# A change to a kernel

A Trainium2 kernel in raw Bass. Each change is traced through the code before it is run; then its result is given, and at the end why.

## The inputs

From the reference program:

~~~python
kernel_name = 'mk_macaron_d1_jaxref_r2_974712'
_drawn_inputs = setup_inputs
def setup_inputs(seed: int=0):
    np.random.seed(seed)
    _w = jnp.asarray
    def _L0_attn_setup():
        import jax, jax.numpy as jnp
        import numpy as np
        B, S, DIM, H = (2, 1024, 512, 16)
        D = DIM // H
        def _xavier(key, shape):
            a = float(np.sqrt(6.0 / (shape[0] + shape[1])))
            return jax.random.uniform(key, shape, minval=-a, maxval=a, dtype=jnp.float32)
        def _split_heads(t):
            b, s, _ = t.shape
            return t.reshape(b, s, H, D).transpose(0, 2, 1, 3).reshape(b * H, s, D)
        key = jax.random.key(seed)
        ks = jax.random.split(key, 8)
        x = jax.random.normal(ks[0], (B, S, DIM), dtype=jnp.float32)
        Wq = _xavier(ks[1], (DIM, DIM))
        Wk = _xavier(ks[2], (DIM, DIM))
        Wv = _xavier(ks[3], (DIM, DIM))
        Wo = _xavier(ks[4], (DIM, DIM))
        bq = jax.random.normal(ks[5], (DIM,), dtype=jnp.float32) * 0.02
        bk = jax.random.normal(ks[6], (DIM,), dtype=jnp.float32) * 0.02
        bv = jax.random.normal(ks[7], (DIM,), dtype=jnp.float32) * 0.02
        bo = jnp.zeros((DIM,), dtype=jnp.float32)
        return {'x': x, 'Wq': Wq, 'bq': bq, 'Wk': Wk, 'bk': bk, 'Wv': Wv, 'bv': bv, 'Wo': Wo, 'bo': bo}
    _L0_attn_in = _L0_attn_setup()
    def _L0_ffn_setup():
        import jax, jax.numpy as jnp
        import numpy as np
        B, S, D, E, H, K = (64, 1024, 512, 32, 2048, 8)
        key = jax.random.key(seed)
        k0, k1, k2, k3 = jax.random.split(key, 4)
        x = jax.random.normal(k0, (B, S, D), jnp.float32)
        gate_w = jax.random.normal(k1, (E, D), jnp.float32) * (1.0 / np.sqrt(D))
        gate_b = jnp.zeros((E,), jnp.float32)
        w1 = jax.random.normal(k2, (E, D + 1, H), jnp.float32) * (1.0 / np.sqrt(D + 1))
        w2 = jax.random.normal(k3, (E, H + 1, D), jnp.float32) * (1.0 / np.sqrt(H + 1))
        return {'x': x, 'gate_w': gate_w, 'gate_b': gate_b, 'w1': w1, 'w2': w2}
    _L0_ffn_in = _L0_ffn_setup()
    _d = {'L0_attn_x': _L0_attn_in['x'], 'L0_attn_Wq': _L0_attn_in['Wq'], 'L0_attn_bq': _L0_attn_in['bq'], 'L0_attn_Wk': _L0_attn_in['Wk'], 'L0_attn_bk': _L0_attn_in['bk'], 'L0_attn_Wv': _L0_attn_in['Wv'], 'L0_attn_bv': _L0_attn_in['bv'], 'L0_attn_Wo': _L0_attn_in['Wo'], 'L0_attn_bo': _L0_attn_in['bo'], 'L0_ffn_gate_w': _L0_ffn_in['gate_w'], 'L0_ffn_gate_b': _L0_ffn_in['gate_b'], 'L0_ffn_w1': _L0_ffn_in['w1'], 'L0_ffn_w2': _L0_ffn_in['w2']}
    _x0 = _d['L0_attn_x']
    _d['L0_attn_x'] = jax.random.normal(jax.random.fold_in(jax.random.key(seed), 1), (8, 1024, 512), dtype=_x0.dtype)
    del _x0
    return _d
def setup_inputs(seed=0):
    import zlib
    import numpy as np
    out = dict(_drawn_inputs(seed))
    spreads = {'L0_attn_bo': (0.0, 0.1), 'L0_ffn_gate_b': (0.0, 2.0)}
    factors = {'L0_attn_bq': 64.0, 'L0_attn_bk': 64.0, 'L0_attn_bv': 2.881}
    for name, (base, spread) in spreads.items():
        noise = np.random.default_rng([zlib.crc32(name.encode()), seed]).standard_normal(out[name].shape)
        drawn = base * np.exp(spread * noise) if base else spread * noise
        out[name] = jnp.asarray(drawn.astype(out[name].dtype))
    for name, factor in factors.items():
        out[name] = (out[name] * factor).astype(out[name].dtype)
    return out
~~~

## The kernel

This version passes the check below. Parts that the changes do not touch are left out, as marked.

~~~python
import concourse.bass as bass
from concourse import mybir
from contextlib import ExitStack
class Engine:
    def __init__(self, eng):
        self.eng, self.met = eng, {}
    def wait_ge(self, sem, value):
        if value > self.met.get(id(sem), 0):
            self.eng.wait_ge(sem, value)
            self.met[id(sem)] = value
    def dma_start(self, out, in_):
        return self.eng.dma_start(out, in_)
def macaron_block(nc, x, Wq, bq, Wk, bk, Wv, bv, Wo, bo, gate_w, gate_b, w1, w2, b2, out):
    F = mybir.dt.float32
# ... lines 15 to 17 left out
    AX = mybir.AxisListType
    B, S, D, E, H = 8, 1024, 512, 32, 2048
    NT = B * S // 128
# ... lines 21 to 27 stand in the diff
    xs = x.rearrange("b (c p) d -> (b c) p d", p=128)
    x2s = xmd.rearrange("(n p) d -> n p d", p=128)
# ... lines 30 to 32 left out
    with ctx:
        SIZE = 57040
        CUT = 38272
        big = ctx.enter_context(nc.sbuf_tensor("big", [128, CUT], F))
        big2 = ctx.enter_context(nc.sbuf_tensor("big2", [128, SIZE - CUT], F))
        base = nc.sbuf_base - 4 * SIZE
        ps = ctx.enter_context(nc.psum_tensor("ps", [128, 8, 512], F))
# ... lines 40 to 48 left out
        SLOT = 4096
        w_at = 4 * SLOT
        xg_at = w_at + 3 * SLOT
        a = Area(xg_at + SLOT)
        m_at = a.at
        M = [a.take(2048).rearrange("p (h t) -> p h t", h=2) for _ in range(2)]
# ... lines 55 to 58 left out
        b_at = a.at
        B1, B2 = a.take(512), a.take(512)
        IDN, TRI = a.take(128), a.take(128)
# ... lines 62 to 64 left out
        BK, BO = a.take(512), a.take(512)
        sm_at = a.at
        SM = a.take(384)
        wo_at = a.at
        WO = a.take(2048).rearrange("p (k n) -> p k n", k=4)
        os_at = a.at
        OS = [a.take(512) for _ in range(8)]
# ... lines 72 to 80 left out
        MT = a.take(256).rearrange("p (c e) -> p c e", c=8)
        assert a.at <= SIZE
        def at(p, n):
            t = Area(p)
            return t.take(n)
# ... lines 86 to 108 left out
        PB, X1 = [], []
        for _ in range(2):
            PB += [s.take(1536).rearrange("p (u n) -> p u n", u=3) for _ in range(2)]
            X1 += [s.take(512) for _ in range(2)]
        ST = s.take(2048).rearrange("p (r n) -> p r n", r=4)
        XT3A = [s.take(512).rearrange("p (k t) -> p k t", k=4) for _ in range(2)]
# ... lines 115 to 120 stand in the diff
        KV = [n3.take(128) for _ in range(2)]
        XT3 = [n3.take(512).rearrange("p (k t) -> p k t", k=4) for _ in range(2)]
        XT3 += XT3A
        assert n3.at <= oc_at + 2048
        PR = B1
        BS = [at(oc_at + 1536, 512), BO]
        B1T = B1.rearrange("p (k e) -> p k e", e=32)
        g1 = Area(oc_at)
# ... lines 129 to 135 stand in the diff
            xg_at, xg_at + 2048, *range(w_at, xg_at, 2048), os_at, os_at + 2048, *range(2 * SLOT, w_at, 2048))]
        NX4 = len(XLA)
        TILES = [[XLA[n // 4][:, n % 4, :] for n in range(4 * NX4)], XN3]
        XS = [at(wo_at + XW * i, XW) for i in range(11)] + [at(xs_at + XW * i, XW) for i in range(5)]
        PICK, RANK = M[0][:, 0, :], M[0][:, 1, :]
        XB = [M[0][:, h, 0:XW] for h in range(2)]
        WB2 = [M[0][:, h, 576:608] for h in range(2)]
# ... lines 143 to 148 left out
        RS = [SM[:, 52 + i:53 + i] for i in range(4)]
        NHALF = SM[:, 56:57]
        GB = SM[:, 57:58]
        HALF = SM[:, 58:59]
        T8 = SM[:, 64:72]
# ... lines 154 to 159 left out
        MVG = [SM[:, 256 + 8 * i:264 + 8 * i].rearrange("p (t m) -> p t m", m=2) for i in range(4)]
        VEG, RSG = ([SM[:, p + 4 * i:p + 4 + 4 * i] for i in range(4)] for p in (288, 304))
        NMG = [SM[:, 320 + 4 * i:324 + 4 * i] for i in range(4)]
        STD = SM[:, 160:224]
# ... lines 164 to 167 left out
        NONE = SM[:, 240:248]
        LATER = SM[:, 256:384]
# ... lines 170 to 175 stand in the diff
        SQ1 = [SM[:, 22 + 8 * i:23 + 8 * i] for i in range(2)]
        NG = NT // 4
# ... lines 178 to 182 left out
        d_xg, d_ring, d_wst = sems("d_xg", 7), sems("d_ring", 8), sems("d_wst", 2)
        d_ring += [d_wst[0], d_wst[1], d_xg[1], d_xg[2]]
        d_xts, d_xgl, d_pst = sems("d_xts", 3), sems("d_xgl", 2), sems("d_pst", 2)
        d_os, d_ms, d_pb = sems("d_os", 2), sems("d_ms", 2), sems("d_pb", 4)
        d_x1, d_x2 = sems("d_x1", 4), sems("d_x2", 2)
        d_mt, d_pick, d_fs = sem("d_mt"), sems("d_pick", 2), sem("d_fs")
# ... lines 189 to 191 left out
        d_x0 = sems("d_x0", 3)
        s_bst4, s_bag4, s_ve4, s_std, s_rs4, s_nm4, s_nma, s_nmp, s_nmd, s_tp4, s_xt4, s_lg4, s_L4 = (sem(n) for n in (
            "s_bst4", "s_bag4", "s_ve4", "s_std", "s_rs4", "s_nm4", "s_nma", "s_nmp", "s_nmd", "s_tp4", "s_xt4",
            "s_lg4", "s_L4"))
        s_top, s_exp, s_rsum, s_wt, s_mtr, s_mt, s_mtok, s_pr3, s_mend, s_mg = (
# ... lines 197 to 201 left out
        s_wth, s_wtl, s_bo, s_bo2, s_xsh, s_xsl, s_pu, s_pea, s_ped = (sem(n) for n in (
            "s_wth", "s_wtl", "s_bo", "s_bo2", "s_xsh", "s_xsl", "s_pu", "s_pea", "s_ped"))
        s_oc, s_ocT, s_och, s_ocl, s_ow, s_os = (sem(n) for n in (
            "s_oc", "s_ocT", "s_och", "s_ocl", "s_ow", "s_os"))
        s_c, s_x1, s_tk, s_tqv, s_x1sq, s_x1ve, s_x1rs, s_x1b = (sem(n) for n in (
            "s_c", "s_x1", "s_tk", "s_tqv", "s_x1sq", "s_x1ve", "s_x1rs", "s_x1b"))
        s_eb, s_qb, s_qe, s_ke, s_v, s_ktT, s_kt, s_qtT, s_qt, s_S, s_st, s_av, s_at = (sem(n) for n in (
            "s_eb", "s_qb", "s_qe", "s_ke", "s_v", "s_ktT", "s_kt", "s_qtT", "s_qt", "s_S", "s_st", "s_av", "s_at"))
# ... lines 210 to 212 left out
            "s_upto", "s_pr", "s_red", "s_rcp", "s_qn", "s_kv", "s_kva", "s_nm"))
# ... lines 214 to 219 stand in the diff
            n = g - 4 * E
# ... lines 221 to 223 left out
        before, last = {}, {}
        for g in range(8 * E):
# ... lines 226 to 230 left out
        ROUNDS = [(0, 2), (2, 4), (4, 6), (6, 7), (7, 8)]
        NR = len(ROUNDS)
# ... lines 233 to 259 left out
        def mm(o, l, r, start, stop):
            return nc.tensor.matmul(o, l, r, start=start, stop=stop, skip_group_check=True)
# ... lines 262 to 265 left out
        def tt(o, p, q, op):
            return nc.vector.tensor_tensor(o, p, q, op)
# ... lines 268 to 280 left out
        def select_pool(pool):
            pool.wait_ge(s_ht0, 4)
            nc.gpsimd.memset(SEL, 0.0).then_inc(s_selc, 1)
            for q in range(4):
                for v in range(4):
                    pool.wait_ge(s_selc, 1 + 4 * q + v)
                    nc.gpsimd.affine_select(out=SEL[:, 0:284], in_=SEL[:, 0:284], compare_op=ALU.not_equal, fill=1.0,
                                            base=28 + v - 1024 * q - 256 * v, pattern=[[-1, 284]],
                                            channel_multiplier=32).then_inc(s_selc, 1)
# ... lines 290 to 299 left out
        def keybias_pool(pool):
            pool.wait_ge(d_bias, 16 * 11)
            pool.wait_ge(s_rs4, NG)
            nc.gpsimd.tensor_tensor(BK, BK, BQ, ALU.add).then_inc(s_bk, 1)
        def consts_act(act):
            act.wait_ge(s_cst, 7)
            nc.scalar.copy(UPTO, TRI).then_inc(s_tri, 1)
            nc.scalar.activation(AFTER, TRI, ACT.Identity, scale=-1.0, bias=1.0).then_inc(s_tri, 1)
        def topk_max(dve, e):
            R_ = quad(e % 8)
            dve.wait_ge(s_L3, 8 * (e - 8) + 8)
            nc.vector.max(T8[R_, :], L[1][R_, :]).then_inc(s_top, 1)
# ... lines 312 to 317 stand in the diff
            R_, b = quad(e % 8), e % 8
            W = M[1][R_, b // 4, :]
            dve.wait_ge(s_top, 4 * (NR + b) + 2)
            nc.vector.tensor_scalar(W, W, LOWEST, None, ALU.is_equal).then_inc(s_top, 1)
        def topk_exp(act, e):
            R_ = quad(e % 8)
            act.wait_ge(s_top, 4 * (NR + e - 8) + 3)
            nc.scalar.activation(L[1][R_, :], L[1][R_, :], ACT.Exp, bias=NMX[R_, :], accum_out=SUM[R_, :]).then_inc(s_exp, 1)
        def topk_weights(dve, e):
            R_, b = quad(e % 8), e % 8
            W = M[1][R_, b // 4, :]
# ... lines 329 to 337 left out
        def round_dve(dve, r):
            R_, half = rows(r)
# ... lines 340 to 352 left out
        def round_weights(dve, r):
            R_, half = rows(r)
            W = M[0][R_, half, :]
# ... lines 356 to 361 left out
        def merge_transpose_pe(pe, e, k):
            b, m = e % 8, e // 8
            q = 32 * (b % 4)
            if m:
                pe.wait_ge(s_wt, NR + b + 1)
            else:
                pe.wait_ge(s_wt, round_of[b] + 1)
            for c in range(8):
                t = nc.tensor.transpose(ps[:, k, 32 * c:32 * c + 32],
                                        M[m][q:q + 32, b // 4, 128 * c:128 * c + 128], IDN[q:q + 32, q:q + 32])
# ... lines 372 to 385 stand in the diff
                    t = mm(ps[32 * c:32 * c + 32, k, :], W[:, 4 * h + c, :],
                           TILES[m][(8 * b + 4 * h + c) % len(TILES[m])], h == 0, h == 1)
            t.then_inc(s_mtok, 1)
        def merge_tokens_act(act, e, k):
            act.wait_ge(s_mtok, e + 1)
            act.wait_ge(s_mend, e)
            nc.scalar.copy(PR3[e // 8], ps[:, k, :]).then_inc(s_pr3, 1)
# ... lines 393 to 573 left out
        def gate_pool(pool):
            pool.wait_ge(s_cst, 7)
            for g in range(NG):
                X, MV_, RS_ = XLA[g % NX4], MVG[g % 4], RSG[g % 4]
# ... lines 578 to 587 left out
        def load_chunk(sp, g):
            e, part = (g // 4) % E, g % 4
            slot = slot_of(g)
            if part < 2:
                src = w1[e, 0:512, :].rearrange("(p k) n -> p k n", k=4)[:, 2 * part:2 * part + 2, :]
            else:
                src = w2[e, part - 2].rearrange("p (j n) -> p j n", j=2)
            if before[g] is not None:
                sp.wait_ge(s_used, before[g] + 1)
            a, b = PIECES[slot]
            if g == 8 * E - 1:
                sp.dma_start(piece(g, 0), src[:, 0, :]).then_inc(d_ring[slot], 16)
                sp.dma_start(piece(g, 1), src[:, 1, :]).then_inc(d_gw, 16)
            elif b == a + 2048:
                sp.dma_start(at(a, SLOT).rearrange("p (k n) -> p k n", k=2), src).then_inc(d_ring[slot], 16)
            else:
                for k in range(2):
                    sp.dma_start(piece(g, k), src[:, k, :]).then_inc(d_ring[slot], 16)
# ... lines 606 to 633 left out
        def experts_sp(sp, p):
            if p == 0:
                load_weight(sp, 2)
                load_output_weight(sp)
                sp.wait_ge(s_mtok, 6)
                load_chunk(sp, 2)
                sp.wait_ge(s_mtok, 7)
                load_chunk(sp, 3)
                load_xg(sp, 0)
                load_xg(sp, 1)
            for e in range(E):
                for g in range(4 * E * p + 4 * e, 4 * E * p + 4 * e + 4):
# ... lines 646 to 651 stand in the diff
                    load_xg(sp, e // 2 + 1)
        def experts_pe(pe, p):
            pe.wait_ge(s_mg, 8 * p + 8)
            for e in range(E):
                x, g = E * p + e, 4 * (E * p + e)
# ... lines 657 to 749 left out
        def experts_dve(dve, p):
            dve.wait_ge(s_btT, p + 1)
            nc.vector.tensor_copy(B1, ps[:, 1, :]).then_inc(s_bt, 1)
            for e in range(E):
# ... lines 754 to 760 left out
                tt(HG[e % 2][:, 0:128].rearrange("p (k c) -> p k c", c=8),
                   ps[:, 1, :].rearrange("p (k c) -> p k c", c=32)[:, :, 0:8],
                   B1T[:, :, e:e + 1].broadcast_to([128, 16, 8]), ALU.add).then_inc(s_hb, 1)
                if p == 0 and e == 0:
                    weight_low_dve(dve, 2)
                    bias_dve(dve)
                    split_dve(dve, 0)
# ... lines 768 to 773 stand in the diff
                    late_dve(dve)
# ... lines 775 to 778 left out
                if p == 1 and e == LAST:
                    dve.wait_ge(s_sel, 16)
                    dve.wait_ge(d_b2, 128)
                    for h in range(2):
                        tt(O[:, h, :], ps[:, 6 + h, :], B2, ALU.add).then_inc(s_o, 1)
# ... lines 784 to 893 left out
        def outer_act(act, v):
            act.wait_ge(s_ow, v + 1)
            nc.scalar.copy(OW[v], ps[:, v % 2, :]).then_inc(s_os, 1)
        def outer_sp(sp, b):
            h = b // 4
            sp.wait_ge(s_o, 2)
            sp.wait_ge(d_pst[h], 16 * (NT // 2))
            sp.dma_start(OS[b][96:128, :], O[quad(b), h, :]).then_inc(d_os[h], 16)
            for u in range(3):
                sp.wait_ge(s_os, 3 * h + u + 1)
# ... lines 904 to 912 stand in the diff
                    sp.dma_start(MS[b % 2][32 * u:32 * u + 32, :], M[0][quad(b), b // 4, :]).then_inc(d_ms[b % 2], 16)
            sp.wait_ge(s_used, 4 * E - 2)
# ... lines 915 to 918 left out
            sp.wait_ge(s_used, 4 * E - 1)
# ... lines 920 to 927 left out
            sp.wait_ge(d_pst[0], 16 * (NT // 2))
            sp.wait_ge(d_pst[1], 16 * (NT // 2 - 1))
            for b in range(4):
                sp.dma_start(OS[b][96:128, :], O[quad(b), 0, :]).then_inc(d_os[0], 16)
            for u in range(3):
                sp.wait_ge(s_os, u + 1)
                for b in range(4):
                    sp.dma_start(OS[b][32 * u:32 * u + 32, :], OW[u][quad(b), :]).then_inc(d_os[0], 16)
# ... lines 936 to 945 stand in the diff
                if 0 <= n - 1 < NT:
                    sp.wait_ge(s_x2, n)
                    sp.dma_start(x2s[n - 1][:, 0:D], X2).then_inc(d_x2[(n - 1) % 2], 16)
                    sp.dma_start(outs[n - 1], X2).then_inc(d_x2[(n - 1) % 2], 16)
                if n >= 13 and (n - 13) % 8 == 0 and n < NT:
                    store_mt(sp, (n - 13) // 8)
# ... lines 952 to 964 stand in the diff
            sp.wait_ge(s_av, NT)
            sp.wait_ge(s_op, NT)
            load_chunk(sp, 4 * E + 6)
            sp.wait_ge(s_x2, NT)
            load_chunk(sp, 4 * E + 7)
# ... lines 970 to 983 left out
        def attention_pe(pe):
# ... lines 985 to 989 left out
            def state_pe(m):
                if m % 8 < 7:
# ... lines 992 to 996 left out
                    for g in range(4):
                        for r in range(4):
                            at_ = 128 * g + 32 * r
# ... lines 1000 to 1005 stand in the diff
            outer_pe(pe, 0)
# ... lines 1007 to 1011 left out
            for n in range(-2, NT + 8):
                live = 0 <= n < NT
                c, i = n % 8, n % 4
                if live:
# ... lines 1016 to 1023 stand in the diff
                            t = mm(ps[:, 4 + r, 128 * g:128 * g + 128], h4(KT)[R_, g, :], h4(QT)[R_, g, :], True, True)
# ... lines 1025 to 1061 left out
                if live:
                    pe.wait_ge(s_at, n)
                    pe.wait_ge(s_kva, kvs(n + 1))
                    if c:
                        for g in range(4):
                            for r in range(4):
                                R_ = slice(32 * r, 32 * r + 32)
# ... lines 1069 to 1071 left out
                    pe.wait_ge(s_st, n + 1)
                    for g in range(4):
                        for r in range(4):
                            o = ps[32 * r:32 * r + 32, 3, 128 * g:128 * g + 128]
                            t = mm(o, PB[i][:, 2, 128 * g + 32 * r:128 * g + 32 * r + 32],
                                   h4(ST[:, r, :])[:, g, :], c == 0, True)
                    t.then_inc(s_av, 1)
# ... lines 1079 to 1096 stand in the diff
                m = n + 1
                if 0 <= m < NT:
# ... lines 1099 to 1104 left out
                    transpose4(0, PB[m % 4][:, 1, :]).then_inc(s_ktT, 1)
                    if m % 8 < 7:
                        pe.wait_ge(s_pr, m + 1)
                        mm(ps[:, 2, :], AFTER, KH, False, False)
                        mm(ps[:, 2, :], AFTER, KL, False, False).then_inc(s_after, 1)
                    pe.wait_ge(s_qn, m + 1)
# ... lines 1111 to 1116 stand in the diff
                    pe.wait_ge(s_ath, n + 1)
                    for g in range(4):
                        mm(ps[:, 0, :], h4(ATH)[:, g, :], WOH[:, g, :], g == 0, False)
                        mm(ps[:, 0, :], h4(ATH)[:, g, :], WOL[:, g, :], False, False)
        def attention_act(act):
# ... lines 1122 to 1128 left out
            act.wait_ge(d_x0[1], 32)
            nc.scalar.copy(WOH, WO).then_inc(s_woh, 1)
            for v in range(1, 5):
                outer_act(act, v)
            for n in range(-2, NT + 8):
                live = 0 <= n < NT
                nxt = 0 <= n + 1 < NT
                m, c = n + 1, n % 8
# ... lines 1137 to 1144 stand in the diff
                    store_act(act, NT - 1)
                if live:
                    act.wait_ge(s_qtT, n + 1)
                    act.wait_ge(s_av, n)
                    nc.scalar.copy(QT, ps[:, 1, :]).then_inc(s_qt, 1)
                if 0 <= n - 2 < NT:
                    t = n - 2
                    act.wait_ge(s_nm, t + 1)
                    if t == 5:
                        act.wait_ge(d_os[1], 16 * 16)
                    if t >= NX:
                        act.wait_ge(s_mtok, 8 + (t - NX) // 8 + 1)
# ... lines 1157 to 1164 stand in the diff
                    act.wait_ge(s_wol, 1)
# ... lines 1166 to 1174 stand in the diff
                    act.wait_ge(s_g3T, n - 1)
                    act.wait_ge(s_lg3, (n - 2) // 4)
                    nc.scalar.copy(XT3[(n - 2) % 4], ps[:, 1, :].rearrange("p (k t) -> p k t", k=4)).then_inc(s_xt3, 1)
                if nxt:
                    nc.scalar.activation(PB[m % 4][:, 2, :], PB[m % 4][:, 2, :], ACT.Identity,
                                         scale=RS[m % 2]).then_inc(s_v, 1)
                if n >= 12 and c == 4:
                    merge_transpose_act(act, 8 + (n - 12) // 8, 1)
                if 0 <= n - 1 < NT:
# ... lines 1184 to 1186 left out
                    nc.scalar.activation(ps[:, 0, :], X2, ACT.Square, bias=SX2[t % 2], scale=-float(D),
                                         accum_out=SQ2[t % 2]).then_inc(s_x2sq, 1)
# ... lines 1189 to 1210 left out
        def attention_dve(dve):
# ... lines 1212 to 1233 left out
            for n in range(-2, NT + 8):
# ... lines 1235 to 1267 left out
                if live and n + 1 < NT:
# ... lines 1269 to 1283 stand in the diff
                    topk_mask(dve, 8 + (n - 10) // 8)
                if n >= 9 and c == 1:
                    topk_max(dve, 8 + (n - 9) // 8)
        def attention_pool(pool):
            pool.wait_ge(s_bo2, 1)
            pool.wait_ge(s_eb, 1)
            for n in range(-2, NT + 1):
# ... lines 1291 to 1318 left out
                if m < NT:
                    j = m % 4
                    pool.wait_ge(s_x1sq, m + 1)
                    pool.wait_ge(s_atl, n + 1)
                    pool.wait_ge(s_qn, n + 2)
                    nc.gpsimd.tensor_scalar(VE[m % 2], SQ1[m % 2], 1.0 / D ** 3, EPS, ALU.mult,
                                            ALU.add).then_inc(s_x1ve, 1)
                    pool.wait_ge(s_x1ve, m + 1)
# ... lines 1327 to 1342 stand in the diff
            pool.wait_ge(s_rank, 1)
            nc.gpsimd.memset(LATER, 1.0).then_inc(s_rank, 1)
            pool.wait_ge(s_rank, 2)
            nc.gpsimd.affine_select(out=LATER, in_=LATER, compare_op=ALU.is_ge, fill=0.0, base=-1,
                                    pattern=[[-1, 128]], channel_multiplier=1).then_inc(s_rank, 1)
# ... lines 1348 to 1350 left out
            for h in range(2):
# ... lines 1352 to 1357 stand in the diff
                                    ALU.add).then_inc(s_own, 1)
            dve.wait_ge(s_own, 1)
            nc.vector.tensor_reduce(LATE, LATE4, AX.X, ALU.add).then_inc(s_own, 1)
            dve.wait_ge(s_own, 2)
            for h in range(2):
# ... lines 1363 to 1369 stand in the diff
            nc.vector.tensor_scalar(PICK, M[1][:, h, :], 0.0, None, ALU.not_equal).then_inc(s_own, 1)
        def rank_pe(pe, h):
            pe.wait_ge(s_rank, 14)
            pe.wait_ge(s_own, 4 + 8 * h + 1)
            for i in range(2):
                t = mm(ps[:, 2 + i, :], LATER, PICK[:, 512 * i:512 * i + 512], True, True)
# ... lines 1376 to 1394 left out
        def gather_pool(pool):
# ... lines 1396 to 1400 left out
            for i in range(16):
                pool.wait_ge(s_own, 4 + 8 * (i // 8) + 7)
                nc.gpsimd.indirect_dma_start(
                    out=XS[i], out_offset=None, in_=xmd,
                    in_offset=bass.IndirectOffsetOnAxis(ap=IDX[:, i:i + 1], axis=0),
                    bounds_check=B * S - 1, oob_is_err=False).then_inc(d_pick[i // 8], 16)
            pool.wait_ge(d_last[1], 16 * 6 + 16 * 2)
            for h in range(2):
                nc.gpsimd.indirect_dma_start(
                    out=XB[h], out_offset=None, in_=xmd,
                    in_offset=bass.IndirectOffsetOnAxis(ap=IDXB[:, h:h + 1], axis=0),
                    bounds_check=B * S - 1, oob_is_err=False).then_inc(d_fs, 16)
        def last_rows_sp(sp):
            sp.wait_ge(s_own, 20)
            for h in range(2):
                for q in range(4):
                    r = 128 * h + 32 * q
                    sp.dma_start(lastd[r:r + 32, :].rearrange("(e j) a -> e (j a)", j=8),
                                 IDX[32 * q + LAST:32 * q + E, 8 * h:8 * h + 8]).then_inc(d_last[0], 16)
            sp.wait_ge(d_last[0], 16 + 16 * 8)
# ... lines 1421 to 1427 stand in the diff
            pe.wait_ge(s_twt, 16)
            pe.wait_ge(s_o, 4)
            pe.wait_ge(s_fout, i - 1)
            for q in range(4):
                R_ = slice(32 * q, 32 * q + 32)
                t = mm(ps[R_, 2 + i % 2, :], WT[i][R_, :], O[R_, h, :], True, True)
            t.then_inc(s_fin, 1)
        def final_dve(dve, i):
            dve.wait_ge(s_fin, i + 1)
# ... lines 1437 to 1443 stand in the diff
            pe.wait_ge(s_twt, 18)
            pe.wait_ge(s_fout, 16)
            for h in range(2):
                pe.wait_ge(s_o, 5 + h)
                for q in range(4):
                    R_ = slice(32 * q, 32 * q + 32)
                    t = mm(ps[R_, 2 + h, :], WB2[h][R_, :], O[R_, h, :], True, True)
# ... lines 1451 to 1456 left out
        def final_pool(pool):
            pool.wait_ge(s_own, 20)
            for i in range(16):
                pool.wait_ge(s_fout, i + 1)
                if i == EARLY:
                    pool.wait_ge(d_ring[slot_of(8 * E - 1)], landed[8 * E - 1])
                nc.gpsimd.indirect_dma_start(
                    out=outr, out_offset=bass.IndirectOffsetOnAxis(ap=IDXA[:, i:i + 1], axis=0),
                    in_=XS[i][:, 0:D], in_offset=None,
                    bounds_check=B * S - 1, oob_is_err=False).then_inc(d_fs, 16)
            for h in range(2):
                pool.wait_ge(s_fout, 17 + h)
                nc.gpsimd.indirect_dma_start(
# ... lines 1470 to 1476 stand in the diff
            sp = Engine(eng)
# ... lines 1478 to 1482 left out
        def _(eng):
            pool = Engine(eng)
            consts_pool(pool)
            gate_pool(pool)
# ... lines 1487 to 1492 stand in the diff
            gather_pool(pool)
# ... lines 1494 to 1544 left out
~~~

## The check

Each version is built for the chip and then run in the instruction-level simulator with its race detector on. The run must end, and the outputs must be finite and agree with the reference within bounds. A version can fail by a data race, a semaphore race, a deadlock, NaN or inf, wrong values, a read of memory that it has not written, or a refusal by the build. The simulator fills memory that was never written with NaN and refuses most reads of bytes that still belong to an earlier tile. The race detector takes semaphore waits and drains, with what follows from them, as order. Queue order serves between TensorE's matmuls and transposes, except in the row-tile case below; on another engine it does not order a compute instruction's write after an earlier compute instruction's read, whatever the distance. It also counts as data races, when nothing orders them, two engines on one PSUM bank and 32-partition quadrant, reads included; two matmuls from different row tiles of one tiling mode into one bank and quadrant; and two Pool instructions in which different Q7 cores both read or both write the same 16 partitions, the cores being counted from each operand's start partition. A wait on an engine's compute instruction covers its earlier compute instructions. Most reads of SBUF or PSUM bytes last written under another tensor's name are refused, padding included.

## Change 1, to the kernel above

~~~diff
--- before.py
+++ after.py
@@ -21,7 +21,13 @@
     LOWEST = -3.4028234663852886e38
     EPS = 1e-5
     xtd = nc.dram_tensor("xt_scratch", (B * S // 512, 128, 4, 512), F).ap()
-    pd = nc.dram_tensor("p_scratch", (NT, 128, 3, D), F).ap()
+    XP = 4 * D + E
+    rowd = [nc.dram_tensor(f"p_weight_x_scratch{b}", (S, XP), F).ap() for b in range(B)]
+    prow = [rowd[n // 8][128 * (n % 8):128 * (n % 8) + 128] for n in range(NT)]
+    pd = [r[:, 0:3 * D].rearrange("p (u d) -> p u d", u=3) for r in prow]
+    wd = [r[:, 3 * D:3 * D + E].rearrange("(c p) e -> p c e", p=128) for r in rowd]
+    x1d = [r[:, 3 * D + E:XP] for r in prow]
+    idxd = nc.dram_tensor("row_scratch", (2, 128, 8), mybir.dt.uint32).ap()
     XW = D + E
     xmd = nc.dram_tensor("x2_weight_scratch", (B * S, XW), F).ap()
     lastd = nc.dram_tensor("last_scratch", (256, 1), mybir.dt.uint32).ap()
@@ -115,6 +121,11 @@
         L = [at(xs_at, 1024), s.take(1024)]
         MS = [at(xg_at + 2048 + 1024 * i, 1024) for i in range(2)]
         assert s.at == 4 * SLOT
+        TILED = 2
+        G = [at(w_at + 2 * SLOT - 64 + XP * i, XP) for i in range(2)]
+        GWT = [at(os_at + 128 * i, 128) for i in range(2)]
+        MTK = [at(m_at + 2048 + 256 * b, 256).rearrange("p (c e) -> p c e", c=8) for b in range(8)]
+        RANK1, POS = at(b_at - 1024, 1024), at(os_at, 1024)
         n3 = Area(hid_at)
         NX = 13
         XN3 = [n3.take(512) for _ in range(NX)]
@@ -129,7 +140,6 @@
         g1.take(512)
         PR3 = [g1.take(512), B2]
         BQ = g1.take(512)
-        MT2 = [MT, B1[:, 0:256].rearrange("p (c e) -> p c e", c=8)]
         LE = at(xs_at + 1024, 1024)
         XT4 = [at(p, 2048).rearrange("p (k t) -> p k t", k=4) for p in (wo_at, hid_at, ht_at)]
         XLA = [at(p, 2048).rearrange("p (t d) -> p t d", t=4) for p in (
@@ -170,6 +180,8 @@
         IDX = nc.alloc_sbuf_tensor_at("idx", [128, 16], mybir.dt.uint32, offset=base + 4 * (sm_at + 160))[:, :]
         IDXA = nc.alloc_sbuf_tensor_at("idxa", [128, 16], mybir.dt.uint32, offset=base + 4 * (sm_at + 176))[:, :]
         IDXB = nc.alloc_sbuf_tensor_at("idxb", [128, 2], mybir.dt.uint32, offset=base + 4 * (sm_at + 192))[:, :]
+        IDX1 = nc.alloc_sbuf_tensor_at("idx1", [128, 16], mybir.dt.uint32, offset=base + 4 * (sm_at + 112))[:, :]
+        IDXG = nc.alloc_sbuf_tensor_at("idxg", [128, 16], mybir.dt.uint32, offset=base + 4 * (sm_at + 128))[:, :]
         LATE4, LATE = SM[:, 194:198], SM[:, 198:199]
         ROW0A = [SM[:, 200 + h:201 + h] for h in range(2)]
         SX1 = [SM[:, 6 + 8 * i:7 + 8 * i] for i in range(2)]
@@ -214,6 +226,21 @@
         s_op, s_x2, s_x2sq, s_x2ve, s_x2rs, s_x2n, s_g3T, s_xt3, s_lg3, s_L3, s_fin, s_fout = (
             sem(n) for n in ("s_op", "s_x2", "s_x2sq", "s_x2ve", "s_x2rs", "s_x2n", "s_g3T", "s_xt3", "s_lg3",
                              "s_L3", "s_fin", "s_fout"))
+        s_rank1, RK0 = s_nmp, 2 * NG - NG // 2
+        s_pos, PO0 = s_ve4, NG
+        s_gwT, GT0 = s_tp4, 4 * NG
+        s_gwt, GW0 = s_nm4, NG
+        s_gc, GC0 = s_lg4, NG
+        s_ga, GA0 = s_nmd, NG
+        d_row, RW0 = d_x0[2], 16
+        d_idx, ID0 = d_xg[3], 32
+        d_xc, XC0 = d_xg[4], 32
+        d_w, W0 = d_xg[5], 32
+        NGR = 2 * (B - TILED)
+        d_g, d_s = d_pick[0], d_fs
+        def turn(n, after):
+            b, k = divmod(n + 12 - after, 8)
+            return b if k == 0 and TILED <= b < B else None
         def slot_of(g):
             if g < 4 * E:
                 return g % 4
@@ -312,6 +339,7 @@
         def topk_replace(dve, e):
             R_, b = quad(e % 8), e % 8
             dve.wait_ge(s_top, 4 * (NR + b) + 1)
+            dve.wait_ge(d_w, W0 + 16 * (B - TILED))
             nc.vector.match_replace(M[1][R_, b // 4, :], T8[R_, :], L[1][R_, :], LOWEST).then_inc(s_top, 1)
             nc.vector.tensor_scalar(NMX[R_, :], T8[R_, 0:1], -1.0, None, ALU.mult).then_inc(s_top, 1)
         def topk_mask(dve, e):
@@ -372,14 +400,15 @@
             t.then_inc(s_mtr, 1)
         def merge_transpose_act(act, e, k):
             act.wait_ge(s_mtr, e + 1)
-            act.wait_ge(s_mtok, e if e >= 8 else e - 1)
+            if e >= 8:
+                act.wait_ge(s_mtok, e)
             if e > 8:
                 act.wait_ge(d_mt, 16 * (e - 8))
-            nc.scalar.copy(MT if e >= 8 else MT2[e % 2],
+            nc.scalar.copy(MT if e >= 8 else MTK[e],
                            ps[:, k, 0:256].rearrange("p (c e) -> p c e", c=8)).then_inc(s_mt, 1)
         def merge_tokens_pe(pe, e, k):
             b, m = e % 8, e // 8
-            W = MT if m else MT2[e % 2]
+            W = MT if m else MTK[e]
             pe.wait_ge(s_mt, e + 1)
             for h in range(2):
                 for c in range(4):
@@ -646,6 +675,8 @@
                     ahead = len(FIRST) if p else 4
                     if (g + ahead) // (4 * E) == p:
                         load_chunk(sp, g + ahead)
+                if p == 0 and e == 6:
+                    rows_sp(sp)
                 if p == 1 and e == 8:
                     last_rows_sp(sp)
                 if p == 0 and e % 2 == 0 and 2 <= e // 2 + 1 < NT // 4:
@@ -768,6 +799,8 @@
                     ahead_dve(dve, 0)
                 if p == 0 and e:
                     ahead_dve(dve, 2 * e)
+                if p == 0 and 2 <= e < 4:
+                    rows_dve(dve, e - 2)
                 if p == 1 and 3 <= e < 5:
                     rank_dve(dve, e - 3)
                 if p == 1 and e == 2:
@@ -904,9 +937,17 @@
                 sp.dma_start(OS[b][32 * u:32 * u + 32, :], OW[3 * h + u][quad(b), :]).then_inc(d_os[h], 16)
         def attention_sp(sp):
             def load_x1(n):
-                sp.dma_start(X1[n % 4], xs[n]).then_inc(d_x1[n % 4], 16)
+                if n >= 8 * TILED:
+                    sp.wait_ge(d_s, 32 * (n // 8 - TILED + 1))
+                sp.dma_start(X1[n % 4], xs[n] if n < 8 * TILED else x1d[n]).then_inc(d_x1[n % 4], 16)
+            def copy_x(n):
+                sp.dma_start(x1d[n], xs[n]).then_inc(d_xc, 16)
+            def store_w(b):
+                sp.dma_start(wd[b], MTK[b]).then_inc(d_w, 16)
             def load_p(n):
                 sp.wait_ge(d_pst[n % 2], 16 * (n // 2 + 1))
+                if n >= 8 * TILED:
+                    sp.wait_ge(d_s, 32 * (n // 8 - TILED + 1))
                 sp.dma_start(PB[n % 4], pd[n]).then_inc(d_pb[n % 4], 16)
             def load_m(b):
                 for u in range(4):
@@ -936,10 +977,23 @@
             for n in range(-2, NT + 2):
                 if 1 <= n < 5:
                     outer_sp(sp, n + 3)
-                if n == NT - 2:
-                    sp.wait_ge(s_c, NT)
+                if n < 2:
+                    store_w(n + 4)
+                    copy_x(2 * n + 20)
+                    copy_x(2 * n + 21)
+                if n in (2, 3):
+                    store_w(n + 4)
+                if n >= 2 and n + 22 < NT:
+                    copy_x(n + 22)
+                if n == 16:
+                    sp.wait_ge(s_c, 8 * TILED)
+                    load_chunk(sp, 4 * E + 4)
+                if n == 50:
+                    sp.wait_ge(s_gc, GC0 + NGR)
                     load_chunk(sp, 4 * E + 3)
-                    load_chunk(sp, 4 * E + 4)
+                if n in (54, 58):
+                    sp.wait_ge(d_s, 16 * NGR)
+                    load_chunk(sp, 4 * E + (n - 50) // 4)
                 if 4 <= n + 3 < NT:
                     sp.wait_ge(s_x2, n)
                     load_x1(n + 3)
@@ -952,13 +1006,9 @@
                 if 0 <= n and n + 4 < NT:
                     sp.wait_ge(s_av, n + 1)
                     load_p(n + 4)
-                m = n + 2
-                if 0 <= m < NT and m % 8 == 7 and m // 8 + 2 < B:
-                    sp.wait_ge(s_c, m + 1)
-                    load_m(m // 8 + 2)
                 if n == NT - 2:
                     load_chunk(sp, 4 * E + 5)
-                if n in (2, 6, 10):
+                if n == 2:
                     sp.wait_ge(s_ow, 6)
                     sp.wait_ge(s_pu, 3 * NT)
                     load_chunk(sp, 4 * E + (n - 2) // 4)
@@ -1000,6 +1050,16 @@
                             t = mm(ps[32 * r:32 * r + 32, k, 32 * g:32 * g + 32], PB[m % 4][:, 1, at_:at_ + 32],
                                    PB[m % 4][:, 2, at_:at_ + 32], True, True)
                     t.then_inc(s_kv, 1)
+            def rows_turn_pe(n):
+                pe.wait_ge(s_st, n + 1)
+                for s_ in (s_tk, s_tqv):
+                    pe.wait_ge(s_, min(n + 3, 8 * TILED))
+                pe.wait_ge(s_x1sq, min(n + 3, 8 * TILED))
+                if turn(n, 2):
+                    rows_weights_pe(pe, turn(n, 2))
+                for i in range(2):
+                    if turn(n, 3 + i):
+                        rows_pe(pe, turn(n, 3 + i), i)
             ahead_pe(pe, NT - 1, (0,))
             center_pe(pe, 0)
             ahead_pe(pe, NT - 1, (1,))
@@ -1016,8 +1076,14 @@
                     pe.wait_ge(s_kt, n + 1)
                     pe.wait_ge(s_qt, n + 1)
                     pe.wait_ge(s_st, n)
-                    for s_ in (s_x1sq, s_tk, s_tqv):
-                        pe.wait_ge(s_, min(n + 2, NT))
+                    pe.wait_ge(s_x1sq, min(n + 2, 8 * TILED))
+                    for s_ in (s_tk, s_tqv):
+                        pe.wait_ge(s_, min(n + 2, 8 * TILED))
+                    if turn(n - 1, 2):
+                        pe.wait_ge(s_gwt, GW0 + turn(n - 1, 2) - TILED + 1)
+                    for k in range(2):
+                        if turn(n - 1, 3 + k):
+                            pe.wait_ge(s_ga, GA0 + 2 * (turn(n - 1, 3 + k) - TILED) + k + 1)
                     for g in range(4):
                         for r in range(4):
                             R_ = slice(32 * r, 32 * r + 32)
@@ -1079,18 +1145,20 @@
                     if n + 1 < NT:
                         state_pe(n + 1)
                 m = n + 2
-                if m < NT:
+                if m < 8 * TILED:
                     if live:
                         pe.wait_ge(s_st, n + 1)
                     for s_ in (s_x1sq, s_tk, s_tqv):
                         pe.wait_ge(s_, n + 2)
                     b = m // 8
-                    pe.wait_ge(d_ms[b % 2], 64 * (b // 2 + 1))
-                    pe.wait_ge(d_os[b // 4], 16 * 16)
+                    pe.wait_ge(d_ms[b], 64)
+                    pe.wait_ge(d_os[0], 16 * 16)
                     for u in range(4):
-                        t = mm(ps[:, 4 + u, :], MS[b % 2][32 * u:32 * u + 32, 128 * (m % 8):128 * (m % 8) + 128],
+                        t = mm(ps[:, 4 + u, :], MS[b][32 * u:32 * u + 32, 128 * (m % 8):128 * (m % 8) + 128],
                                OS[b][32 * u:32 * u + 32, :], True, True)
                     t.then_inc(s_c, 1)
+                else:
+                    rows_turn_pe(n)
                 if n == -2:
                     outer_pe(pe, 5)
                     ahead_pe(pe, NT - 1, (2,))
@@ -1111,6 +1179,8 @@
                     pe.wait_ge(s_xt3, n - 1)
                     bank1(n)
                     transpose4(1, PB[m % 4][:, 0, :]).then_inc(s_qtT, 1)
+                if 0 <= n < 8 * TILED - 2:
+                    rows_turn_pe(n)
                 if live:
                     pe.wait_ge(s_kt, min(n + 2, NT))
                     pe.wait_ge(s_x2sq, n)
@@ -1137,8 +1207,11 @@
                 if nxt:
                     act.wait_ge(s_x1, m + 1)
                     act.wait_ge(s_x1ve, m - 1)
-                    nc.scalar.activation(ps[:, 7, :], X1[m % 4], ACT.Square, bias=SX1[m % 2], scale=-float(D),
-                                         accum_out=SQ1[m % 2]).then_inc(s_x1sq, 1)
+                    if m == 8 * TILED:
+                        act.wait_ge(d_ms[0], 64)
+                        act.wait_ge(d_ms[1], 64)
+                    nc.scalar.activation(ps[:, 7, :] if m < 8 * TILED else M[0][:, 0, 0:D], X1[m % 4], ACT.Square,
+                                         bias=SX1[m % 2], scale=-float(D), accum_out=SQ1[m % 2]).then_inc(s_x1sq, 1)
                 if n == -1:
                     outer_act(act, 5)
                 if n == 0:
@@ -1157,8 +1230,12 @@
                     nc.scalar.activation(XN3[t % NX], X2, ACT.Identity, bias=NM[t % 2],
                                          scale=RS[2 + t % 2]).then_inc(s_x2n, 1)
                 if nxt:
-                    act.wait_ge(s_tk, m + 1)
+                    act.wait_ge(*((s_tqv, m + 1) if m < 8 * TILED else (d_pb[m % 4], 16 * (m // 4 + 1))))
                     act.wait_ge(s_x1rs, m + 1)
+                    nc.scalar.activation(PB[m % 4][:, 0, :], PB[m % 4][:, 0, :], ACT.Exp,
+                                         scale=RS[m % 2]).then_inc(s_qe, 1)
+                    if m < 8 * TILED:
+                        act.wait_ge(s_tk, m + 1)
                     nc.scalar.activation(PB[m % 4][:, 1, :], PB[m % 4][:, 1, :], ACT.Exp,
                                          scale=RS[m % 2]).then_inc(s_ke, 1)
                     act.wait_ge(s_ke, m + 1)
@@ -1166,9 +1243,6 @@
                     act.wait_ge(s_upto, m)
                     act.wait_ge(s_after, kvs(m))
                     nc.scalar.copy(KH, PB[m % 4][:, 1, :]).then_inc(s_kh, 1)
-                    act.wait_ge(s_tqv, m + 1)
-                    nc.scalar.activation(PB[m % 4][:, 0, :], PB[m % 4][:, 0, :], ACT.Exp,
-                                         scale=RS[m % 2]).then_inc(s_qe, 1)
                 if n >= 11 and c == 3:
                     topk_exp(act, 8 + (n - 11) // 8)
                 if 0 <= n - 2 < NT:
@@ -1269,15 +1343,23 @@
                     state_dve(n + 1)
                 m = n + 2
                 if m < NT:
-                    dve.wait_ge(s_c, m + 1)
                     dve.wait_ge(d_x1[m % 4], 16 * (m // 4 + 1))
                     dve.wait_ge(s_x1sq, m - 1)
+                if m < 8 * TILED:
+                    dve.wait_ge(s_c, m + 1)
                     nc.vector.scalar_tensor_tensor(out=X1[m % 4], in0=ps[:, 7, :], scalar=0.5, in1=X1[m % 4],
                                                    op0=ALU.mult, op1=ALU.add,
                                                    accum_out=SX1[m % 2]).then_inc(s_x1, 1)
                     dve.wait_ge(d_pb[m % 4], 16 * (m // 4 + 1))
+                    tt(PB[m % 4][:, 0::2, :], ps[:, 4:7:2, :], PB[m % 4][:, 0::2, :], ALU.add).then_inc(s_tqv, 1)
                     tt(PB[m % 4][:, 1, :], ps[:, 5, :], PB[m % 4][:, 1, :], ALU.add).then_inc(s_tk, 1)
-                    tt(PB[m % 4][:, 0::2, :], ps[:, 4:7:2, :], PB[m % 4][:, 0::2, :], ALU.add).then_inc(s_tqv, 1)
+                elif m < NT:
+                    nc.vector.tensor_reduce(SX1[m % 2], X1[m % 4], AX.X, ALU.add).then_inc(s_x1, 1)
+                if turn(n, 2):
+                    rows_weights_dve(dve, turn(n, 2))
+                for i in range(2):
+                    if turn(n, 3 + i):
+                        rows_add_dve(dve, turn(n, 3 + i), i)
                 if n == -2:
                     ahead_dve(dve, NT - 1)
                 if n >= 10 and c == 2:
@@ -1327,16 +1409,21 @@
                     for s_ in (s_ke, s_qe, s_v):
                         pool.wait_ge(s_, m - 1)
                     nc.gpsimd.tensor_tensor(RS[m % 2], VE[m % 2], NHALF, ALU.pow).then_inc(s_x1rs, 1)
+                    pool.wait_ge(s_qe, m + 1)
+                    pool.wait_ge(s_x1rs, m + 1)
+                    nc.gpsimd.tensor_tensor(PB[j][:, 0, :], PB[j][:, 0, :], BK, ALU.mult).then_inc(s_qb, 1)
                     pool.wait_ge(s_kh, m + 1)
-                    pool.wait_ge(s_x1rs, m + 1)
+                    pool.wait_ge(s_qb, m + 1)
                     nc.gpsimd.tensor_tensor(KL, PB[j][:, 1, :], KH.bitcast(F), ALU.subtract).then_inc(s_kl, 1)
-                    pool.wait_ge(s_qe, m + 1)
                     pool.wait_ge(s_kl, m + 1)
-                    nc.gpsimd.tensor_tensor(PB[j][:, 0, :], PB[j][:, 0, :], BK, ALU.mult).then_inc(s_qb, 1)
-                    pool.wait_ge(s_qb, m + 1)
                     nc.gpsimd.tensor_tensor(X1[j], X1[j], BO, ALU.add).then_inc(s_x1b, 1)
+                if turn(n, 0):
+                    rows_gather_pool(pool, turn(n, 0))
+                for i in range(2):
+                    if turn(n, 5 + i):
+                        rows_scatter_pool(pool, turn(n, 5 + i), i)
         def rank_pool(pool):
-            pool.wait_ge(s_c, NT)
+            pool.wait_ge(s_c, 8 * TILED)
             pool.wait_ge(s_used, 4 * E + 5)
             nc.gpsimd.iota(RANK, [[1, S]], base=1, channel_multiplier=0,
                            allow_small_or_imprecise_dtypes=True).then_inc(s_rank, 1)
@@ -1352,6 +1439,78 @@
                 for q in range(4):
                     pool.wait_ge(s_rank, 6 + 4 * h + q)
                     nc.gpsimd.memset(ROW0[h][32 * q:32 * q + 32, :], float(S * (4 * h + q) - 1)).then_inc(s_rank, 1)
+        def rows_pool(pool):
+            nc.gpsimd.iota(RANK1, [[1, S]], base=1, channel_multiplier=0,
+                           allow_small_or_imprecise_dtypes=True).then_inc(s_rank1, 1)
+        def rows_dve(dve, h):
+            n = PO0 + 4 * h
+            dve.wait_ge(s_rank1, RK0 + 1)
+            dve.wait_ge(s_wth, 3)
+            dve.wait_ge(s_wt, NR)
+            dve.wait_ge(s_pos, n)
+            nc.vector.scalar_tensor_tensor(out=POS, in0=M[0][:, h, :], scalar=0.0, in1=RANK1, op0=ALU.not_equal,
+                                           op1=ALU.mult).then_inc(s_pos, 1)
+            dve.wait_ge(s_pos, n + 1)
+            nc.vector.max(T8, POS).then_inc(s_pos, 1)
+            dve.wait_ge(s_pos, n + 2)
+            nc.vector.tensor_scalar(NONE, T8, 0.0, float(4 * B * S), ALU.is_equal, ALU.mult).then_inc(s_pos, 1)
+            dve.wait_ge(s_pos, n + 3)
+            nc.vector.scalar_tensor_tensor(out=IDX1[:, 8 * h:8 * h + 8], in0=T8, scalar=-1.0, in1=NONE, op0=ALU.add,
+                                           op1=ALU.add).then_inc(s_pos, 1)
+        def rows_sp(sp):
+            sp.wait_ge(s_pos, PO0 + 8)
+            for h in range(2):
+                sp.dma_start(idxd[h], IDX1[:, 8 * h:8 * h + 8]).then_inc(d_row, 16)
+            sp.wait_ge(d_row, RW0 + 32)
+            sp.dma_start(IDXG.rearrange("r (b i) -> r b i", i=2),
+                         idxd.rearrange("h p j -> (h p j)").rearrange("(b r i) -> r b i", r=128, i=2)).then_inc(d_idx, 16)
+        def rows_gather_pool(pool, b):
+            pool.wait_ge(d_idx, ID0 + 16)
+            pool.wait_ge(d_xc, XC0 + 128 * (b - TILED + 1))
+            pool.wait_ge(d_w, W0 + 16 * (b - TILED + 1))
+            for i in range(2):
+                pool.wait_ge(d_pst[i], 16 * (NT // 2))
+            pool.wait_ge(s_ow, 6)
+            pool.wait_ge(s_pu, 3 * NT)
+            pool.wait_ge(d_s, 32 * (b - TILED))
+            for i in range(2):
+                nc.gpsimd.indirect_dma_start(
+                    out=G[i], out_offset=None, in_=rowd[b],
+                    in_offset=bass.IndirectOffsetOnAxis(ap=IDXG[:, 2 * b + i:2 * b + i + 1], axis=0),
+                    bounds_check=S - 1, oob_is_err=False).then_inc(d_g, 16)
+        def rows_scatter_pool(pool, b, i):
+            pool.wait_ge(s_ga, GA0 + 2 * (b - TILED) + 2)
+            pool.wait_ge(d_s, 32 * (b - TILED) + 16 * i)
+            nc.gpsimd.indirect_dma_start(
+                out=rowd[b], out_offset=bass.IndirectOffsetOnAxis(ap=IDXG[:, 2 * b + i:2 * b + i + 1], axis=0),
+                in_=G[i], in_offset=None,
+                bounds_check=S - 1, oob_is_err=False).then_inc(d_s, 16)
+        def rows_weights_pe(pe, b):
+            pe.wait_ge(d_g, 32 * (b - TILED + 1))
+            for i in range(2):
+                for u in range(4):
+                    t = mm(ps[32 * u:32 * u + 32, 4, 128 * i:128 * i + 128], G[i][:, 3 * D:3 * D + E], IDN, True, True)
+            t.then_inc(s_gwT, 1)
+        def rows_weights_dve(dve, b):
+            dve.wait_ge(s_gwT, GT0 + b - TILED + 1)
+            dve.wait_ge(s_gc, GC0 + 2 * (b - TILED))
+            dve.wait_ge(s_c, 8)
+            nc.vector.tensor_copy(at(os_at, 256), ps[:, 4, 0:256]).then_inc(s_gwt, 1)
+        def rows_pe(pe, b, i):
+            pe.wait_ge(s_gwt, GW0 + b - TILED + 1)
+            pe.wait_ge(d_os[b // 4], 16 * 16)
+            pe.wait_ge(s_ga, GA0 + 2 * (b - TILED) + i)
+            for u in range(4):
+                R_ = slice(32 * u, 32 * u + 32)
+                t = mm(ps[:, 4 + u, :], GWT[i][R_, :], OS[b][R_, :], True, True)
+            t.then_inc(s_gc, 1)
+        def rows_add_dve(dve, b, i):
+            dve.wait_ge(s_gc, GC0 + 2 * (b - TILED) + i + 1)
+            P3 = G[i][:, 0:3 * D].rearrange("p (u n) -> p u n", u=3)
+            X_ = G[i][:, 3 * D + E:XP]
+            tt(P3, ps[:, 4:7, :], P3, ALU.add)
+            nc.vector.scalar_tensor_tensor(out=X_, in0=ps[:, 7, :], scalar=0.5, in1=X_, op0=ALU.mult,
+                                           op1=ALU.add).then_inc(s_ga, 1)
         def late_dve(dve):
             dve.wait_ge(s_rank, 14)
             nc.vector.tensor_reduce(LATE4, IDN.rearrange("p (q e) -> p q e", q=4)[:, :, LAST:E], AX.X,
@@ -1363,7 +1522,7 @@
                 nc.vector.scalar_tensor_tensor(out=ROW0A[h], in0=LATE, scalar=float(4 * B * S), in1=ROW0[h],
                                                op0=ALU.mult, op1=ALU.add).then_inc(s_own, 1)
         def pick_dve(dve, h):
-            dve.wait_ge(s_c, NT)
+            dve.wait_ge(s_x1sq, NT)
             dve.wait_ge(s_used, 4 * E + 5)
             if h:
                 dve.wait_ge(s_own, 8)
@@ -1421,7 +1580,7 @@
             for h in range(2):
                 sp.dma_start(IDXB[:, h:h + 1], lastd[128 * h:128 * h + 128, :]).then_inc(d_last[1], 16)
         def weight_dve(dve, i):
-            dve.wait_ge(d_pick[i // 8], 16 * 8)
+            dve.wait_ge(d_pick[i // 8], 16 * 8 + (0 if i // 8 else 16 * NGR))
             nc.vector.transpose(WT[i], XS[i][:, D:XW]).then_inc(s_twt, 1)
         def final_pe(pe, i):
             h = i // 8
@@ -1437,7 +1596,7 @@
             nc.vector.scalar_tensor_tensor(out=XS[i][:, 0:D], in0=ps[:, 2 + i % 2, :], scalar=0.5,
                                            in1=XS[i][:, 0:D], op0=ALU.mult, op1=ALU.add).then_inc(s_fout, 1)
         def weight_last_dve(dve):
-            dve.wait_ge(d_fs, 16 * 2)
+            dve.wait_ge(d_fs, 16 * NGR + 16 * 2)
             for h in range(2):
                 nc.vector.transpose(WB2[h], XB[h][:, D:XW]).then_inc(s_twt, 1)
         def last_pe(pe):
@@ -1470,7 +1629,7 @@
                     out=outr, out_offset=bass.IndirectOffsetOnAxis(ap=IDXB[:, h:h + 1], axis=0),
                     in_=XB[h][:, 0:D], in_offset=None,
                     bounds_check=B * S - 1, oob_is_err=False).then_inc(d_fs, 16)
-            pool.wait_ge(d_fs, 16 * 20)
+            pool.wait_ge(d_fs, 16 * NGR + 16 * 20)
         block = ctx.enter_context(nc.Block())
         @block.sync
         def _(eng):
@@ -1487,6 +1646,7 @@
             keybias_pool(pool)
             hidden_pool(pool, 0)
             select_pool(pool)
+            rows_pool(pool)
             attention_pool(pool)
             hidden_pool(pool, 1)
             rank_pool(pool)
~~~

### Trace

1. Hunks in order.
   - DRAM: `pd` becomes columns of per-batch `rowd[b]`, 4·512+32 = 2080 wide (p, weights, x). `idxd` is new.
   - SBUF: `G`, `GWT`, `MTK` (in M[1]), `RANK1`, `POS`, `IDX1`, `IDXG`. `MT2` goes.
   - Semaphores: old ones are reused with offsets, such as `d_xc` = `d_xg[4]` and `d_w` = `d_xg[5]`, both from 32.
   - `topk_replace` waits on all `d_w`. The merge writes `MTK[e]`. `rows_sp` and `rows_dve` join experts pass 0.
   - `attention_sp`: `copy_x`, `store_w`, `d_s` waits, moved chunk loads, `load_m` dropped for b ≥ 2.
   - PE, ACT, DVE and Pool: dense correction only for tiles below 16. Batches 2..7 use gather, add and scatter, with banks 4..7.
   - Final counts grow by `NGR` = 12.

2. Layout. `w_at` = 16384, so `G` starts at 16384+8192−64 = 24512. Two tiles of 2080 end at 28672 = `xg_at`, so `G` stops exactly before the xg area. `MTK` takes 8·256 = 2048 words from `m_at + 2048`, exactly M[1]. Its next writer, `topk_replace`, has `dve.wait_ge(d_w, W0 + 16 * (B - TILED))`, a wait on all six stores. The neighbours of `RANK1` and SM 112..144 are in lines left out.

3. Are the indices right? `POS` holds position+1 where M[0] is nonzero. `max` takes eight per expert row, and −1 gives a token within the batch. An empty entry gains 4·B·S and fails `bounds_check=S - 1`. The flat order of `idxd` is (h·128+p)·8+j = 256·b+8·e+j, which the `(b r i)` view splits into two lists of 128.
   A token picked by two experts is gathered twice. Both gathers precede either scatter, since the scatter waits `s_ga` at +2. Each copy adds the whole 32-expert row of weights, so duplicates write equal values. The second scatter waits for `16 * i` more on `d_s`. Values hold.

4. Are the new matmuls legal? `rows_weights_pe` transposes G's 32 weight columns through `IDN` into quadrant u of bank 4. A later `start=True` clears only bits, as the Trainium skill says for PSUM, so the columns of i=0 keep their data. `rows_pe` puts row tile u in bank 4+u, so no two row tiles share a bank. `GWT` overwrites OS[0], guarded by `dve.wait_ge(s_c, 8)`, which ends batch 0's use of it.

5. PSUM order. For b=2, `turn` gives gather n=4, weights n=6, adds n=7 and 8, scatters n=9 and 10. At n=7 PE waits s_tk, s_tqv and s_x1sq ≥ 10, so tile 9's readers of banks 4..7 are done. The scores of n=8 wait `s_ga`, whose increment follows both DVE reads. From m=16 the ACT square goes to `M[0][:, 0, 0:D]`, after both `d_ms` reach 64.
   Can s_x1sq ≥ n+3 deadlock PE? Tile n+2 is squared at ACT's n+1. Where the wait is n+3, for n up to 13, the printed ACT waits of iteration n are on PE work issued before `rows_turn_pe(n)`: the s_ktT and s_qtT transposes precede it, and x2 concerns tile n−1. No cycle shows; lines 1189 to 1210 are left out.

6. SP progress. `load_x1(16)` runs at SP n=13 and needs `d_s` 32. Those scatters come at Pool n=9 and 10, which need tiles up to 12 only. At n=50 SP needs the last `s_gc`, from PE n=48, whose inputs were loaded before. The batch 3 scatter at Pool n=17 needs x1 tiles loaded after SP met 32, so the partial `d_s` wait is met by the first two scatters only.

7. The other counted DMA waits. `d_row` waits for its whole 32. `d_g` waits 32 per batch, and the next batch's gather waits `d_s` of the previous one, which follows its adds; so no later gather is in flight. These close.

8. `d_xc`: `copy_x` increments it by 16. Before n=2 the copies are 16..23, two per iteration from n=−2 to 1. At n=2 SP issues copy 24, at n=3 copy 25, and so on to copy 63 at n=41. The Pool gather of batch 2, at Pool n=4, has `pool.wait_ge(d_xc, XC0 + 128 * (b - TILED + 1))`, which is 32+128 = 160.
   Does anything hold copy 24 until the first eight have landed? SP never waits on `d_xc`. Before n=2 it waits s_x2 ≥ 1 for `load_x1(4)`, which comes from tile 0 and says nothing of these DRAM copies. Pool's wait at n=4 is not a condition of SP's n=2 either. So copies 24 and 25 can be in flight with 16..23, and their increments can help reach 160.

9. Does the shared SP queue save it? The Trainium skill on DMA says completion is not FIFO per issuing engine, that a wait at 16·(k+1) with two DMAs in flight on one semaphore can pass before DMA k has landed, and that each in-flight slot needs its own semaphore. So the count of 160 alone does not identify copies 16..23.

10. `d_w` has the same form. `store_w(2)` to `store_w(7)` go out at n = −2..3 with no `d_w` wait between them. The b=2 gather waits 32+16 = 48, which the sixteen engine increments of store 2 and of later stores can meet together. By the count alone the gather could read weights of batch 2 not yet stored. The total waited in `topk_replace` is safe; the partial waits of the gather are not safe by their count alone.

11. Contrast with printed waits: `d_x1` and `d_pb` rotate over four semaphores by tile, `d_ms` is awaited at its batch's whole 64, and `d_os` at all sixteen DMAs. These separate the DMAs in flight or await a whole group. The two new streams do neither.

12. Reordered exponents. For m ≥ 16 ACT waits `d_pb` before the q exponent, covering k and v too. Pool multiplies q by `BK` after s_qe, then subtracts KL after s_kh and s_qb, so each in-place write has its source awaited. `rank_pool` writes M[0][:, 1], whose late `load_m` readers are gone, and `pick_dve` waits s_x1sq NT before writing the square's scratch area. These close.

13. Weighing. Index arithmetic, banks and buffer reuse hold as far as printed. The fault is the intermediate waits on `d_w` and `d_xc` with later DMAs on the same semaphores unordered. It appears at the first gather, batch 2. In a typical timing the old copies have long landed and values would be right, so the failure forecast is the detector's semaphore race, with a missing DRAM order as its consequence. The doubt is whether the detector lets one queue's increments stand in order.

Verdict before the run: it fails with a semaphore race (chance of passing: 40 in 100).

### Result

The version failed with a data race.

~~~text
RaceCondition: Single-core race (core 0)
WRITE(big) without proper synchronization with prior op WRITE(big) that updates d_xg1 to 64, but this WRITE only waited on d_xg1 >= 48. The prior op is SDMA packets on HWDGE queue of SP (qSPDynamicHW) engines 0,1,2,3,4,5,6,7,8,9,10,11,12,13,14,15 (#346 on engine 0).
Prior Instruction I-652 :  SP DMACopy wait:S[s_c]>=16 out=[dt.float32@big_set+30720:[[38272, 128], [1, 4096]]] in=[dt.float32@in_L0_ffn_w1_set+1050624:[[8192, 128], [1, 4096]]] queue=qSPDynamicHW mode=Copy oob_is_err=True cce_op=AluOpType.bypass single_packet=False ant_dge_precooked=True  update:S[d_xg1]+=16
Current Instruction I-5302 : ACT Activation wait:S[s_x1ve]>=16 out=[dt.float32@big_set+32768:[[38272, 128], [1, 512]], dt.float32@big2_set+3742:[[18768, 128], [1, 1]]] in=[dt.float32@big_set+7680:[[38272, 128], [1, 512]], dt.float32@big2_set+3726:[[18768, 128], [1, 1]], -512, 0] func=ActivationFunctionType.Square  update:S[s_x1sq]++1
~~~

## Trying a fix

The message names two writes to `big`. I-652 is SP's load of chunk `4 * E + 4`, held by s_c >= 16, into 30720..34816 and raising d_xg1 to 64. I-5302 is an ACT square, held by s_x1ve >= 16, into 32768..33280. `m_at` is 28672 + 4096 = 32768, so that scratch, `M[0][:, 0, 0:D]`, lies inside the chunk. The change loads the chunk at n == 16, while squares 17 to 63 still write there and would spoil w1. The load has to follow the last square; `pick_dve` already awaits `s_x1sq` at NT for this area, so the scratch stays and the load returns to NT - 2. Steps 8 to 10 suspected another fault, partial counts on `d_xc` and `d_w`; SP now awaits each group before the next.

~~~diff
--- before.py
+++ after.py
@@ -942,6 +942,9 @@
                 sp.dma_start(X1[n % 4], xs[n] if n < 8 * TILED else x1d[n]).then_inc(d_x1[n % 4], 16)
             def copy_x(n):
+                if n % 8 == 0:
+                    sp.wait_ge(d_xc, XC0 + 16 * (n - 8 * TILED))
                 sp.dma_start(x1d[n], xs[n]).then_inc(d_xc, 16)
             def store_w(b):
+                sp.wait_ge(d_w, W0 + 16 * (b - TILED))
                 sp.dma_start(wd[b], MTK[b]).then_inc(d_w, 16)
             def load_p(n):
@@ -986,7 +989,4 @@
                 if n >= 2 and n + 22 < NT:
                     copy_x(n + 22)
-                if n == 16:
-                    sp.wait_ge(s_c, 8 * TILED)
-                    load_chunk(sp, 4 * E + 4)
                 if n == 50:
                     sp.wait_ge(s_gc, GC0 + NGR)
@@ -1008,4 +1008,6 @@
                     load_p(n + 4)
                 if n == NT - 2:
+                    sp.wait_ge(s_x1sq, NT)
+                    load_chunk(sp, 4 * E + 4)
                     load_chunk(sp, 4 * E + 5)
                 if n == 2:
~~~

At NT - 2 SP awaits all 64 squares, whose inputs were loaded by n = 60, after storing tile 61; so no cycle shows. DVE's earlier waits carry `s_c` at 16 into those squares. The `d_xc` and `d_w` waits need only DMAs already issued, provided both semaphores start from 32. The doubt is a second fault in the later chunk loads at n = 50, 54 and 58, whose slots rest on left-out lines. Chance of passing: 66 in 100.

The patched version deadlocked.

~~~text
DeadlockException: Deadlock detected!
simulate(): machine quiescent with 21 timeline(s) still parked — deadlock:
  core 0 I-1007: parked on SemWait { wait: SyncWait { sync_type: semaphore, id: 250, ant_name: Some("s_lg3"), wait_mode: sem_ge_imm, wait_value: Some(16), wait_reg: None }, receive_overhead_ns: 0 }
  core 0 I-21850: parked on SemWait { wait: SyncWait { sync_type: semaphore, id: 224, ant_name: Some("s_st"), wait_mode: sem_ge_imm, wait_value: Some(65), wait_reg: None }, receive_overhead_ns: 12 }
  core 0 I-3443: parked on SemWait { wait: SyncWait { sync_type: semaphore, id: 177, ant_name: Some("s_mtok"), wait_mode: sem_ge_imm, wait_value: Some(16), wait_reg: None }, receive_overhead_ns: 35 }
  core 0 I-3445: parked on DeviceAcquire { device: Engine { engine: Pool, component: WAIT_STAGE }, role: OTHER, parts: DeviceParts { mask: 65535, mode: 0 } }
[cut]
~~~

### A second try, on top of the first

The first race is gone, and a deadlock that it hid now shows. I-21850 is parked on s_st >= 65. `s_st` counts score tiles and its printed waits reach only NT = 64. `rows_turn_pe(n)` waits `s_st` at n + 1, and `attention_pe` runs it from the `else` of `if m < 8 * TILED` for every n up to NT + 7; at n = 64 it asks for 65. The code before guarded its wait by `if live`. PE stops there, so the drain iterations' gate and merge work is not issued; the parked s_lg3 >= 16 and s_mtok >= 16 likely follow from that. The message is cut after four of 21. The repair caps the count at NT; the other waits of the helper are capped already, and `turn` ends its weights and adds at batch 7.

~~~diff
--- before.py
+++ after.py
@@ -1054,5 +1054,5 @@
                     t.then_inc(s_kv, 1)
             def rows_turn_pe(n):
-                pe.wait_ge(s_st, n + 1)
+                pe.wait_ge(s_st, min(n + 1, NT))
                 for s_ in (s_tk, s_tqv):
                     pe.wait_ge(s_, min(n + 3, 8 * TILED))
~~~

With the cap, iterations 64 to 71 ask for 64, which tile 63 supplies and which PE has already awaited; earlier iterations keep their waits. No order is lost, since no batch has a turn after n = 48. The run had passed the batch gathers and adds and the chunk loads at n = 50 to 62, so what remains untested is the rest of the drain iterations, the second expert pass, the ranking and the final counts grown by `NGR`, which recount correctly. Chance of passing: 77 in 100.

The patched version passed the check.

The pass confirms the moved load and the cap on `s_st`, in the simulator only, since the patched version was not run on a chip. Both faults are cured, and the early load of chunk `4 * E + 4` is given up. The `d_xc` and `d_w` waits, whose base of 32 rests on left-out lines, were not tested alone. "No batch has a turn after n = 48" holds for PE and DVE, but not for Pool: `rows_scatter_pool` serves batch 7 at 49 and 50.

## Why change 1 failed

The rule is the check's: two engines' writes to the same bytes need an order through semaphore waits or drains. Before the change the square went to `ps[:, 7, :]` and the load waited `s_c` at NT.

The second rule is plain counting: a wait above all that its semaphore will ever receive cannot end. `if m < NT` kept the drain iterations out before. The increments of `s_st` stand in left-out lines; that they end at 64 is read from its printed waits and from the message.

A chip would be harmed: by the code, squares up to m = 63 overwrite weights that pass 1 has yet to use.

The trace in hindsight. Step 5 went wrong twice. It cleared `M[0][:, 0, 0:D]` once `d_ms` had reached 64, which covers only the earlier reads of M[0], and did not ask what else would write there during tiles 16 to 63. It also looked for a cycle in `rows_turn_pe` through `s_x1sq`, and left out the helper's `s_st` wait in the iterations after the last tile.

Step 1 listed "moved chunk loads", yet step 6 followed only the progress of SP and did not ask where `load_chunk(sp, 4 * E + 4)` at n = 16 puts its bytes. `pick_dve` and `rank_pool` gave the hint: both write M[0] only after `wait_ge(s_used, 4 * E + 5)`, the use of that very chunk. Step 12 quoted the new `s_x1sq` wait in `pick_dve` and still closed. Step 13 then said that buffer reuse holds, which is false.

Steps 8 to 10 named partial waits on `d_xc` and `d_w`, and step 13 forecast a semaphore race from them. No run reported one. The Trainium skill on DMA says that completion is not FIFO per issuing engine and that such a shared count can pass early, so the waits that the patched version adds there have a reason, but the runs do not show that the check needs them.

To carry over. When a change moves a load earlier or gives an engine new scratch space, compare the byte ranges of loads and scratch for the whole life of the loaded chunk, using the existing waits on the chunk's use as the map. When it adds a wait to a loop that runs past the last tile, evaluate the count in those last iterations too.
